# Later schedule for the chunk-state and state-to-output steps of the Mamba block, with the softplus activation moved within its slot

A Trainium2 kernel in raw Bass, reviewed for correctness before it was run.

## The reference

~~~python
import numpy as np
import jax
import jax.numpy as jnp
def _softmax(x, axis=-1):
    return jax.nn.softmax(x, axis=axis)
def _gelu(x):
    return jax.nn.gelu(x, approximate=True)
def _silu(x):
    return jax.nn.silu(x)
def _sigmoid(x):
    return jax.nn.sigmoid(x)
def _layernorm(x, axis=-1, eps=1e-05):
    m = jnp.mean(x, axis=axis, keepdims=True)
    v = jnp.var(x, axis=axis, keepdims=True)
    return (x - m) / jnp.sqrt(v + eps)
def _scatter_add(tgt, idx, src, axis=0):
    return tgt.at[idx].add(src)
def _segment_sum(src, seg, n):
    return jax.ops.segment_sum(src, seg, n)
kernel_name = 'mk_sandwich_d1_jaxref_r8_f81cf0'
def setup_inputs(seed: int=0):
    np.random.seed(seed)
    _w = jnp.asarray
    def _L0_attn_setup():
        import jax, jax.numpy as jnp
        import numpy as np
        D_MODEL = 256
        NHEADS = 32
        D_STATE = 64
        HEADDIM = D_MODEL // NHEADS
        D_INNER = D_MODEL
        D_CONV = 4
        CHUNK = 128
        BATCH = 2
        SEQLEN = 256
        CONV_DIM = D_INNER + 2 * NHEADS * D_STATE
        PROJ_DIM = 2 * D_INNER + 2 * NHEADS * D_STATE + NHEADS
        def _segsum(x):
            T = x.shape[-1]
            cs = jnp.cumsum(x, axis=-1)
            ss = cs[..., :, None] - cs[..., None, :]
            mask = jnp.tril(jnp.ones((T, T), dtype=bool))
            return jnp.where(mask, ss, -jnp.inf)
        def _ssd(X, A, B, C, block_len):
            b, l, h, p = X.shape
            c = l // block_len
            X = X.reshape(b, c, block_len, h, p)
            B = B.reshape(b, c, block_len, h, -1)
            C = C.reshape(b, c, block_len, h, -1)
            A = A.reshape(b, c, block_len, h).transpose(0, 3, 1, 2)
            A_cumsum = jnp.cumsum(A, axis=-1)
            L = jnp.exp(_segsum(A))
            Y_diag = jnp.einsum('bclhn,bcshn,bhcls,bcshp->bclhp', C, B, L, X)
            decay_states = jnp.exp(A_cumsum[..., -1:] - A_cumsum)
            states = jnp.einsum('bclhn,bhcl,bclhp->bchpn', B, decay_states, X)
            states = jnp.concatenate([jnp.zeros_like(states[:, :1]), states], axis=1)
            decay_chunk = jnp.exp(_segsum(jnp.pad(A_cumsum[..., -1], ((0, 0), (0, 0), (1, 0)))))
            new_states = jnp.einsum('bhzc,bchpn->bzhpn', decay_chunk, states)
            states = new_states[:, :-1]
            Y_off = jnp.einsum('bclhn,bchpn,bhcl->bclhp', C, states, jnp.exp(A_cumsum))
            return (Y_diag + Y_off).reshape(b, l, h, p)
        key = jax.random.key(seed)
        ks = jax.random.split(key, 6)
        s = 0.02
        return {'u': jax.random.normal(ks[0], (BATCH, SEQLEN, D_MODEL), jnp.float32), 'W_in': jax.random.normal(ks[1], (PROJ_DIM, D_MODEL), jnp.float32) * s, 'z_bias': jax.random.normal(ks[2], (D_INNER,), jnp.float32) * s, 'conv_w': jax.random.normal(ks[3], (CONV_DIM, D_CONV), jnp.float32) * s, 'conv_b': jax.random.normal(ks[4], (CONV_DIM,), jnp.float32) * s, 'D': jnp.ones((NHEADS,), jnp.float32), 'rms_w': jnp.ones((D_INNER,), jnp.float32), 'W_out': jax.random.normal(ks[5], (D_MODEL, D_INNER), jnp.float32) * s}
    _L0_attn_in = _L0_attn_setup()
    def _L0_ffn_setup():
        import jax, jax.numpy as jnp
        import numpy as np
        H = 256
        key = jax.random.key(seed)
        ks = jax.random.split(key, 10)
        s = 1.0 / np.sqrt(H)
        x = jax.random.normal(ks[0], (4, 256, H), dtype=jnp.float32)
        Wg = jax.random.uniform(ks[1], (2, H), jnp.float32, -s, s)
        W0a = jax.random.uniform(ks[2], (2 * H, H), jnp.float32, -s, s)
        b0a = jax.random.uniform(ks[3], (2 * H,), jnp.float32, -s, s)
        W0b = jax.random.uniform(ks[4], (H, 2 * H), jnp.float32, -s, s)
        b0b = jax.random.uniform(ks[5], (H,), jnp.float32, -s, s)
        W1a = jax.random.uniform(ks[6], (2 * H, H), jnp.float32, -s, s)
        b1a = jax.random.uniform(ks[7], (2 * H,), jnp.float32, -s, s)
        W1b = jax.random.uniform(ks[8], (H, 2 * H), jnp.float32, -s, s)
        b1b = jax.random.uniform(ks[9], (H,), jnp.float32, -s, s)
        return {'x': x, 'Wg': Wg, 'W0a': W0a, 'b0a': b0a, 'W0b': W0b, 'b0b': b0b, 'W1a': W1a, 'b1a': b1a, 'W1b': W1b, 'b1b': b1b}
    _L0_ffn_in = _L0_ffn_setup()
    _d = {'L0_attn_u': _L0_attn_in['u'], 'L0_attn_W_in': _L0_attn_in['W_in'], 'L0_attn_z_bias': _L0_attn_in['z_bias'], 'L0_attn_conv_w': _L0_attn_in['conv_w'], 'L0_attn_conv_b': _L0_attn_in['conv_b'], 'L0_attn_D': _L0_attn_in['D'], 'L0_attn_rms_w': _L0_attn_in['rms_w'], 'L0_attn_W_out': _L0_attn_in['W_out'], 'L0_ffn_Wg': _L0_ffn_in['Wg'], 'L0_ffn_W0a': _L0_ffn_in['W0a'], 'L0_ffn_b0a': _L0_ffn_in['b0a'], 'L0_ffn_W0b': _L0_ffn_in['W0b'], 'L0_ffn_b0b': _L0_ffn_in['b0b'], 'L0_ffn_W1a': _L0_ffn_in['W1a'], 'L0_ffn_b1a': _L0_ffn_in['b1a'], 'L0_ffn_W1b': _L0_ffn_in['W1b'], 'L0_ffn_b1b': _L0_ffn_in['b1b']}
    _x0 = _d['L0_attn_u']
    _d['L0_attn_u'] = jax.random.normal(jax.random.fold_in(jax.random.key(seed), 1), (16, 256, 256), dtype=_x0.dtype)
    del _x0
    return _d
def reference(L0_attn_u, L0_attn_W_in, L0_attn_z_bias, L0_attn_conv_w, L0_attn_conv_b, L0_attn_D, L0_attn_rms_w, L0_attn_W_out, L0_ffn_Wg, L0_ffn_W0a, L0_ffn_b0a, L0_ffn_W0b, L0_ffn_b0b, L0_ffn_W1a, L0_ffn_b1a, L0_ffn_W1b, L0_ffn_b1b):
    def _L0_attn_ref(u, W_in, z_bias, conv_w, conv_b, D, rms_w, W_out):
        import jax, jax.numpy as jnp
        import numpy as np
        D_MODEL = 256
        NHEADS = 32
        D_STATE = 64
        HEADDIM = D_MODEL // NHEADS
        D_INNER = D_MODEL
        D_CONV = 4
        CHUNK = 128
        BATCH = 2
        SEQLEN = 256
        CONV_DIM = D_INNER + 2 * NHEADS * D_STATE
        PROJ_DIM = 2 * D_INNER + 2 * NHEADS * D_STATE + NHEADS
        def _segsum(x):
            T = x.shape[-1]
            cs = jnp.cumsum(x, axis=-1)
            ss = cs[..., :, None] - cs[..., None, :]
            mask = jnp.tril(jnp.ones((T, T), dtype=bool))
            return jnp.where(mask, ss, -jnp.inf)
        def _ssd(X, A, B, C, block_len):
            b, l, h, p = X.shape
            c = l // block_len
            X = X.reshape(b, c, block_len, h, p)
            B = B.reshape(b, c, block_len, h, -1)
            C = C.reshape(b, c, block_len, h, -1)
            A = A.reshape(b, c, block_len, h).transpose(0, 3, 1, 2)
            A_cumsum = jnp.cumsum(A, axis=-1)
            L = jnp.exp(_segsum(A))
            Y_diag = jnp.einsum('bclhn,bcshn,bhcls,bcshp->bclhp', C, B, L, X)
            decay_states = jnp.exp(A_cumsum[..., -1:] - A_cumsum)
            states = jnp.einsum('bclhn,bhcl,bclhp->bchpn', B, decay_states, X)
            states = jnp.concatenate([jnp.zeros_like(states[:, :1]), states], axis=1)
            decay_chunk = jnp.exp(_segsum(jnp.pad(A_cumsum[..., -1], ((0, 0), (0, 0), (1, 0)))))
            new_states = jnp.einsum('bhzc,bchpn->bzhpn', decay_chunk, states)
            states = new_states[:, :-1]
            Y_off = jnp.einsum('bclhn,bchpn,bhcl->bclhp', C, states, jnp.exp(A_cumsum))
            return (Y_diag + Y_off).reshape(b, l, h, p)
        b, L, _ = u.shape
        proj = jnp.einsum('bld,ed->ble', u, W_in)
        xBC, z, A_log = jnp.split(proj, [CONV_DIM, CONV_DIM + D_INNER], axis=-1)
        z = z + z_bias
        A_log = -jax.nn.softplus(A_log)
        xp = jnp.pad(xBC, ((0, 0), (D_CONV - 1, 0), (0, 0)))
        conv = conv_b + sum((xp[:, w:w + L, :] * conv_w[:, w] for w in range(D_CONV)))
        xBC = jax.nn.silu(conv)
        x, Bm, Cm = jnp.split(xBC, [D_INNER, D_INNER + NHEADS * D_STATE], axis=-1)
        X = x.reshape(b, L, NHEADS, HEADDIM)
        Bm = Bm.reshape(b, L, NHEADS, D_STATE)
        Cm = Cm.reshape(b, L, NHEADS, D_STATE)
        Y = _ssd(X, A_log, Bm, Cm, CHUNK)
        Y = Y + D[None, None, :, None] * X
        y = Y.reshape(b, L, D_INNER)
        yg = y * jax.nn.silu(z)
        yn = yg * jax.lax.rsqrt(jnp.mean(yg * yg, axis=-1, keepdims=True) + 1e-05) * rms_w
        return jnp.einsum('ble,de->bld', yn, W_out)
    def _L0_ffn_ref(x, Wg, W0a, b0a, W0b, b0b, W1a, b1a, W1b, b1b):
        import jax, jax.numpy as jnp
        import numpy as np
        H = 256
        scores = jax.nn.softmax(jnp.einsum('bsh,eh->bse', x, Wg), axis=-1)
        top_expert = jnp.argmax(scores, axis=-1)
        h0 = jax.nn.gelu(jnp.einsum('bsh,fh->bsf', x, W0a) + b0a, approximate=False)
        out0 = jnp.einsum('bsf,hf->bsh', h0, W0b) + b0b
        h1 = jax.nn.relu(jnp.einsum('bsh,fh->bsf', x, W1a) + b1a)
        out1 = jnp.einsum('bsf,hf->bsh', h1, W1b) + b1b
        mask0 = (top_expert == 0).astype(x.dtype)[..., None]
        return out0 * mask0 + out1 * (1.0 - mask0)
    x = L0_attn_u
    x = x + _layernorm(_L0_attn_ref(_layernorm(x, axis=-1), L0_attn_W_in, L0_attn_z_bias, L0_attn_conv_w, L0_attn_conv_b, L0_attn_D, L0_attn_rms_w, L0_attn_W_out), axis=-1)
    x = x + _layernorm(_L0_ffn_ref(_layernorm(x, axis=-1), L0_ffn_Wg, L0_ffn_W0a, L0_ffn_b0a, L0_ffn_W0b, L0_ffn_b0b, L0_ffn_W1a, L0_ffn_b1a, L0_ffn_W1b, L0_ffn_b1b), axis=-1)
    return x
_drawn_inputs = setup_inputs
def setup_inputs(seed=0):
    import zlib
    import numpy as np
    out = dict(_drawn_inputs(seed))
    spreads = {'L0_attn_D': (1.0, 0.2), 'L0_attn_rms_w': (1.0, 0.2)}
    factors = {}
    for name, (base, spread) in spreads.items():
        noise = np.random.default_rng([zlib.crc32(name.encode()), seed]).standard_normal(out[name].shape)
        drawn = base * np.exp(spread * noise) if base else spread * noise
        out[name] = jnp.asarray(drawn.astype(out[name].dtype))
    for name, factor in factors.items():
        out[name] = (out[name] * factor).astype(out[name].dtype)
    return out
~~~

## The kernel before

This version passed the check below.

Parts that the change does not touch are left out, as marked.

~~~python
from contextlib import ExitStack
import concourse.bass as bass
import numpy as np
from concourse import mybir
F32 = mybir.dt.float32
F32R = mybir.dt.float32r
BF16 = mybir.dt.bfloat16
ALU = mybir.AluOpType
ACT = mybir.ActivationFunctionType
P = 128
BATCH, SEQ, DM = 16, 256, 256
HEADS, NSTATE, HDIM, TAPS = 32, 64, 8, 4
PAIRS = BATCH // 2
TOK = 2 * SEQ
NBC = TOK // P
KT = DM // P
XT = HEADS * HDIM // P
NT = HEADS * NSTATE // P
TILES = XT + 2 * NT
QUADS, QH, QT = 4, 8, 8
SLOTS = 2 * NT
ZA = DM + HEADS
FF = 2 * DM
FT = FF // P
EPS = 1e-5
LAG = 11
STEP = 4
GUARDS = P // STEP - 1
CSL = 3 * QH
HPT = CSL + 3 + GUARDS
def za_blocks(n):
    return {0: (0, 1), 1: (2,), 2: (3,)}.get(n, ())
def slot_jobs(n, first):
    jobs = []
    g = n - LAG
    q, u = (g % SLOTS) // QH, g % QH
    tag = "-" if g < 0 else ""
    if u == 3 and (g >= 0 or not first):
        jobs.append(f"ST{q}{tag}")
    jobs += [f"ZA{c}" for c in za_blocks(n)]
    if n == LAG:
        jobs.append("XT0")
    if u in (0, 1) and (g >= 0 or not first):
        jobs.append(f"BT{q}{u}{tag}")
    if n == LAG:
        jobs.append("XT1")
    if n in (4, 5):
        jobs.append("CST" if n == 4 else "CSK")
    if not first:
        if n == 15:
            jobs += ["YT0-", "YT1-"]
        if n in (16, 17):
            jobs.append(f"OP{n - 16}-")
    if n == SLOTS - 1:
        jobs += ["XH0+", "XH1+"]
    return jobs
JOBS = {first: sum((slot_jobs(n, first) for n in range(SLOTS)), []) for first in (True, False)}
TAIL_JOBS = ["BT30-", "BT31-", "ST3-", "YT0-", "YT1-", "OP0-", "OP1-"]
JOBS_AHEAD = KT
JOBS_FIRST, JOBS_EACH = len(JOBS[True]), len(JOBS[False])
def taker(name):
    return "act" if name[:2] in ("BT", "XT", "OP") else "dve"
def count_of(names, engine):
    return sum(taker(name) == engine for name in names)
assert JOBS_EACH % 2 == 0
LEAD = [3, 2, 2, 2, 2, 2, 2, 2]
def decays_of(n):
    return range(LEAD[(n - 1) % QH], LEAD[n % QH] + 1)
def seq(n):
    return (1, 3)[n] if n < 2 else n + XT
def lay_out():
    nx, ns = HEADS * HDIM, HEADS * NSTATE
    first = {0: 0, 2: P}
    for t in range(NT):
        first[seq(2 * t)] = nx + t * P
        first[seq(2 * t + 1)] = nx + ns + t * P
    return np.concatenate([np.arange(P) + first[m] for m in range(TILES)])
def constants():
    s = np.arange(P)
    ident = np.eye(P, dtype=np.float32)
    upto = -(s[:, None] <= s[None, :]).astype(np.float32)
    beyond = -(s[:, None] > s[None, :]).astype(np.float32)
    mats = np.stack([ident, upto, beyond], axis=1).reshape(P, 3 * P)
    pick = np.zeros((HPT, QH, NBC, P), np.float32)
    for part in range(3):
        for k in range(QH):
            pick[part * QH + k, k] = -1.0
    for r in range(GUARDS):
        pick[CSL + 3 + r, :, :, :(r + 1) * STEP] = -1e30
    marks = np.zeros((HPT - CSL, QUADS, NBC, P), np.float32)
    marks[:3] = 1.0
    for r in range(GUARDS):
        marks[3 + r, :, :, (r + 1) * STEP:(r + 2) * STEP] = 1.0
    return np.ascontiguousarray(mats), pick.reshape(HPT, QH, TOK), marks.reshape(HPT - CSL, QUADS, TOK)
def mamba_block(nc, u, w_tiles, w_za, z_bias, conv_w, conv_b, d_skip, rms_w, w_out, mats, pick, marks, cs_dram, x1_dram):
    with ExitStack() as ctx:
        def sb(name, shape, dt=F32):
            return ctx.enter_context(nc.sbuf_tensor(name, shape, dt))
        def ps(name, shape=(P, 512)):
            return ctx.enter_context(nc.psum_tensor(name, list(shape), F32))
        def sem(name):
            return ctx.enter_context(nc.semaphore(name))
        w_hi, w_lo = sb("w_hi", [P, KT, TILES * P], F32R), sb("w_lo", [P, KT, TILES * P], F32R)
        za_hi, za_lo = sb("za_hi", [P, KT, ZA], F32R), sb("za_lo", [P, KT, ZA], F32R)
        wo_hi, wo_lo = sb("wo_hi", [P, KT, DM], F32R), sb("wo_lo", [P, KT, DM], F32R)
        bc = sb("bc", [P, 2 * QT, TOK])
        xT = sb("xT", [P, XT, TOK])
        u_in = sb("u_in", [P, NBC, DM])
        u_norm = sb("u_norm", [P, NBC, DM])
        xh_hi, xh_lo = sb("xh_hi", [P, KT, TOK], F32R), sb("xh_lo", [P, KT, TOK], F32R)
        z_raw, z_silu = sb("z_raw", [P, NBC, DM]), sb("z_silu", [P, NBC, DM])
        u_res = z_raw
        x_tok = sb("x_tok", [P, NBC, DM])
        x_skip = sb("x_skip", [P, NBC, DM])
        x_dec = sb("x_dec", [P, 2, DM])
# ... lines 116 to 119 left out
        NL, NM = 4, 2
# ... lines 121 to 151 left out
        s_tfull = sem("s_tfull")
        s_tdone = {"dve": sem("s_tdone_dve"), "act": sem("s_tdone_act")}
        s_tc = sem("s_tc")
        s_proj = sem("s_proj")
# ... lines 156 to 181 left out
        def place(name, i):
            if isinstance(i, int) and i == PAIRS:
                return TAIL_JOBS.index(name)
            return JOBS[isinstance(i, int) and i == 0].index(name)
        def job(name, i):
            return jobs_before(i) + place(name, i)
# ... lines 188 to 190 left out
        def jobs_of(i):
            return TAIL_JOBS if isinstance(i, int) and i == PAIRS else JOBS[isinstance(i, int) and i == 0]
        def taken_before(engine, i):
            ahead = JOBS_AHEAD if engine == "dve" else 0
            if isinstance(i, int) and i == 0:
                return ahead
            each = count_of(JOBS[False], engine)
            return i * each + (ahead + count_of(JOBS[True], engine) - each)
        def wait_taken(eng, name, i):
            upto_it = jobs_of(i)[:place(name, i) + 1]
            eng.wait_ge(s_tdone[taker(name)], taken_before(taker(name), i) + count_of(upto_it, taker(name)))
        def wait_bank(eng, name, i):
            k = place(name, i)
            if k >= 2:
                wait_taken(eng, jobs_of(i)[k - 2], i)
            else:
                eng.wait_ge(s_tdone["dve"], taken_before("dve", i) + (k - 1))
        def flat(t):
            return t[:].rearrange("p a b -> p (a b)")
# ... lines 210 to 214 left out
        def decay_heads(n, i):
            found = []
            for d in decays_of(n):
                g = n - LAG + d
                if g >= 0:
                    found.append((i, g))
                elif not (isinstance(i, int) and i == 0):
                    found.append((i - 1, g + SLOTS))
            return found
        def tile_of(n):
            return n % (2 * QT)
        WQ = TILES * P // 2
# ... lines 227 to 229 left out
        def _(sp_):
# ... lines 231 to 247 left out
            def one_pass(i):
                first = isinstance(i, int)
                sp_.wait_ge(s_ln, i * 13 + 13)
                sp_.dma_start(u_in[:], of_pass(u_p, (i + 1) % PAIRS)).then_inc(s_u, 16)
                sp_.wait_ge(s_parts, i * 3 + 3)
                sp_.sem_inc(s_held, 1)
                if not first:
                    sp_.wait_ge(s_dstat3, i * 48)
                    sp_.sem_inc(s_held, 1)
# ... lines 257 to 260 left out
                sp_.sem_inc(s_held, 1)
                if not first:
                    sp_.wait_ge(s_d, i * SLOTS - QH)
                else:
                    sp_.wait_ge(s_pick, 48)
                early = QUADS - 1
                for part in range(3):
                    sp_.dma_start(d_stat[part * QH:(part + 1) * QH, 0:early],
                                  cs_dram[part, 0:early * QH].rearrange("(q k) n -> k q n", k=QH)).then_inc(s_dstat, 16)
                for q in range(QUADS):
                    if q == 1:
                        if not first:
                            sp_.wait_ge(s_d, i * SLOTS)
                        for part in range(3):
                            sp_.dma_start(d_stat[part * QH:(part + 1) * QH, early],
                                          cs_dram[part, early * QH:]).then_inc(s_dstat3, 16)
                    if q == 2 and not first:
                        residual(i - 1, i)
                    if q >= 2 or not first:
                        sp_.wait_ge(s_d, i * SLOTS + QH * (q - 1))
                    sp_.dma_start(d_mov[CSL:CSL + 3, q % 2],
                                  cs_dram[:, q * QH:(q + 1) * QH, :]).then_inc(s_dmov[q % 2], 16)
                    if q == 2 and not first:
                        store(i - 1)
            def residual(i, body):
# ... lines 286 to 298 left out
        def _(pe):
# ... lines 300 to 313 left out
            def project(i, m, between=lambda: None):
                if not (isinstance(i, int) and i == 0 and m < 2):
                    pe.wait_ge(s_tap0, i * TILES + m - 1)
                if m == 0:
                    pe.wait_ge(s_tdone["dve"], taken_before("dve", i))
                for k in range(KT):
                    if k:
# ... lines 321 to 330 left out
            def cumsums(i):
                t = open_job("CST", i)
                pe.wait_ge(s_sp, i + 1)
                for c in range(NBC):
                    r = nc.tensor.matmul(t[0:HEADS, c * P:(c + 1) * P], sp[:, c], upto, start=True, stop=True)
                r.then_inc(s_tfull, 1)
            def token_cumsums(i):
                t = open_job("CSK", i)
                for c in range(NBC):
                    r = nc.tensor.matmul(t[:, c * HEADS:(c + 1) * HEADS], upto if c % 2 else beyond, sp[:, c],
                                         start=True, stop=True)
                r.then_inc(s_tfull, 1)
            def x_transposes(i, x):
# ... lines 344 to 349 left out
            def decay_exponents(i, g):
# ... lines 351 to 359 left out
                for c in range(NBC):
                    r = nc.tensor.matmul(p_d[:, c * P:(c + 1) * P], d_stat[:, q, c * P:(c + 1) * P],
                                         d_mov[:, q % 2, k, c * P:(c + 1) * P], start=True, stop=True)
                r.then_inc(s_d, 1)
            def scores(i, g):
                q, k = g // QH, g % QH
                if k % 2 == 0:
                    pe.wait_ge(s_silu, i * NT + 4 * q + k // 2 + 1)
                if not (isinstance(i, int) and i == 0 and g < 2):
                    pe.wait_ge(s_m, i * SLOTS + g - 1)
                rows = slice((g % 2) * NSTATE, (g % 2 + 1) * NSTATE)
                tb = tile_of(q * QT + 2 * (k // 2))
                for c in range(NBC):
                    r = nc.tensor.matmul(p_g[g % 2][:, c * P:(c + 1) * P], bc[rows, tb, c * P:(c + 1) * P],
                                         bc[rows, tb + 1, c * P:(c + 1) * P], start=True, stop=True)
                r.then_inc(s_g, 1)
            def mix_x(i, g):
                q, k = g // QH, g % QH
                pe.wait_ge(s_m, i * SLOTS + g + 1)
                if k == 0 and not (isinstance(i, int) and i == 0 and q == 0):
                    pe.wait_ge(s_yev, i * 12 + 3 * q)
                if g == 0:
                    wait_taken(pe, "XT1", i)
                for c in range(NBC):
                    r = nc.tensor.matmul(p_y[:, c * 64 + k * HDIM:c * 64 + (k + 1) * HDIM],
                                         mixed[:, g % NM, c * P:(c + 1) * P],
                                         x_tok[:, c, g * HDIM:(g + 1) * HDIM], start=True, stop=True)
                r.then_inc(s_y, 1)
            def b_transposes(i, q, h, body, tag):
                t = open_job(f"BT{q}{h}{tag}", body)
                pe.wait_ge(s_silu, i * NT + 4 * q + 2 * h + 2)
                for j in range(2):
                    for b in range(2):
                        tb = tile_of(q * QT + 2 * (2 * h + j))
                        r = nc.tensor.transpose(t[:, (2 * j + b) * P:(2 * j + b + 1) * P],
                                                bc[:, tb, 2 * b * P:(2 * b + 1) * P], ident)
                r.then_inc(s_tfull, 1)
            def chunk_states(i, q, body, tag, pairs):
                if 0 in pairs:
                    open_job(f"ST{q}{tag}", body)
                    wait_taken(pe, f"BT{q}0{tag}", body)
                    pe.wait_ge(s_xdec, i + 1)
                if 2 in pairs:
                    wait_taken(pe, f"BT{q}1{tag}", body)
                t = p_t[bank(f"ST{q}{tag}", body)]
                for j in pairs:
                    for b in range(2):
                        a = (j % 2) * 2 + b
                        at = (2 * j + b) * 2 * HDIM
                        r = nc.tensor.matmul(t[:, at:at + 2 * HDIM], b_tok[:, j // 2, a * P:(a + 1) * P],
                                             x_dec[:, b, (q * QH + 2 * j) * HDIM:(q * QH + 2 * j + 2) * HDIM],
                                             start=True, stop=True)
                if 3 in pairs:
                    r.then_inc(s_tfull, 1)
            def y_from_state(i, q, body, tag, pairs):
                if 0 in pairs:
                    wait_taken(pe, f"ST{q}{tag}", body)
                for j in pairs:
                    for b in range(2):
                        tc_ = tile_of(q * QT + 2 * j + 1)
                        at = 256 + b * 64 + 2 * j * HDIM
                        r = nc.tensor.matmul(p_y[:, at:at + 2 * HDIM], bc[:, tc_, (2 * b + 1) * P:(2 * b + 2) * P],
                                             states[:, j, b, :], start=True, stop=True)
                r.then_inc(s_yoff, 1)
            def y_transposes(i, body):
                pe.wait_ge(s_yn, i * 4 + 4)
                for k in range(KT):
                    t = open_job(f"YT{k}-", body)
                    for c in range(NBC):
                        r = nc.tensor.transpose(t[:, c * P:(c + 1) * P], yg[:, c, k * P:(k + 1) * P], ident)
                    r.then_inc(s_tfull, 1)
            def project_out(i, h, body):
                t = open_job(f"OP{h}-", body)
                wait_taken(pe, "YT1-", body)
                for j in range(2):
                    for k in range(KT):
                        cols = slice((2 * h + j) * P, (2 * h + j + 1) * P)
                        r = split3(t[:, j * DM:(j + 1) * DM], yT_hi[:, k, cols], yT_lo[:, k, cols],
                                   wo_hi[:, k], wo_lo[:, k], k, k == KT - 1)
                r.then_inc(s_tfull, 1)
            def some_states(n, i, early, tail=False):
                now = None if tail and n >= LAG else heads_at(n, i)
                if now:
                    ii, g = now
                    q, u = g // QH, g % QH
                    tag = "-" if n - LAG < 0 else ""
                    if u in (2, 3):
                        chunk_states(ii, q, i, tag, (2 * (u - 2) + (0 if early else 1),))
                    if u >= 4 and not early:
                        y_from_state(ii, q, i, tag, (u - 4,))
            def attend(n, i, tail=False):
                ahead = [(ii, g) for ii, g in decay_heads(n, i) if not tail or ii is not i]
                for ii, g in ahead[:-1]:
                    decay_exponents(ii, g)
                now = None if tail and n >= LAG else heads_at(n, i)
                if now:
                    ii, g = now
                    q, u = g // QH, g % QH
                    tag = "-" if n - LAG < 0 else ""
                    scores(ii, g)
                some_states(n, i, False, tail)
                for ii, g in ahead[-1:]:
                    decay_exponents(ii, g)
                if n == LAG and not tail:
                    x_transposes(i, 0)
                behind = heads_at(n - 1, i)
                if behind:
                    mix_x(*behind)
                if now:
                    if u in (0, 1):
                        b_transposes(ii, q, u, i, tag)
                if n == LAG and not tail:
                    x_transposes(i, 1)
            def one_pass(i):
                first = isinstance(i, int)
                for n in range(SLOTS):
                    if n == 0:
                        attend(n, i)
                    if n < XT:
                        project(i, 2 * n)
                    project(i, seq(n), lambda: some_states(n, i, True))
                    for c in za_blocks(n):
                        project_za(i, c)
                    if n:
                        attend(n, i)
                    if n == 4:
                        cumsums(i)
                    if n == 5:
                        token_cumsums(i)
                    if not first:
                        if n == 15:
                            y_transposes(i - 1, i)
                        if n in (16, 17):
                            project_out(i - 1, n - 16, i)
                norm_transposes(i + 1, i)
            pe.wait_ge(s_const, 16 * 6)
            norm_transposes(0, None)
            pe.wait_ge(s_wsplit, 8)
# ... lines 498 to 501 left out
            for n in range(LAG + 1):
                some_states(n, PAIRS, True, tail=True)
                attend(n, PAIRS, tail=True)
            y_transposes(PAIRS - 1, PAIRS)
            project_out(PAIRS - 1, 0, PAIRS)
            project_out(PAIRS - 1, 1, PAIRS)
        @block.scalar
        def _(act):
            def newest_tap(i, m, n=None):
                if n is not None:
                    q, j = n // QT, (n % QT) // 2
                    if q >= 2 or not isinstance(i, int):
                        act.wait_ge(s_g, i * SLOTS + (q - 2) * QH + 2 * j + 2)
                        if n % 2:
                            act.wait_ge(s_yoff, i * 16 + 4 * (q - 2) + j + 1)
                    elif n == 0:
                        act.wait_ge(s_wsplit, 8)
                    dst = bc[:, tile_of(n)]
                else:
                    if m == 0 and isinstance(i, int):
                        act.wait_ge(s_const, 16 * 6)
                    elif m == 0:
                        act.wait_ge(s_tfull, jobs_before(i))
                    dst = xT[:, m // 2]
# ... lines 526 to 538 left out
            def silu_z(i):
# ... lines 540 to 544 left out
                nc.scalar.activation(z_silu[:].rearrange("p a b -> p (a b)"), z_raw[:].rearrange("p a b -> p (a b)"),
                                     ACT.Silu).then_inc(s_zsilu, 1)
            def softplus(i):
                act.wait_ge(s_abs, i + 1)
                nc.scalar.activation(a_abs[:].rearrange("p a b -> p (a b)"), a_abs[:].rearrange("p a b -> p (a b)"),
# ... lines 550 to 562 left out
                if not (isinstance(i, int) and i == 0 and g < NL):
                    act.wait_ge(s_m, i * SLOTS + g - NL + 1)
                nc.scalar.activation(decay[:, g % NL], p_d[:], ACT.Exp).then_inc(s_exp, 1)
            def copy_out(dst, t):
                nc.scalar.activation(dst, t, ACT.Copy).then_inc(s_tdone["act"], 1)
            def take(name, i):
                act.wait_ge(s_tfull, job(name, i) + 1)
                return p_t[bank(name, i)]
            def take_x(i, x):
                t = take(f"XT{x}", i)
                if not isinstance(i, int) and x == 0:
                    act.wait_ge(s_y, i * SLOTS)
                    act.wait_ge(s_xskip, i * 5)
                copy_out(x_tok[:, :, x * P:(x + 1) * P], t[:].rearrange("p (c n) -> p c n", c=NBC))
            def take_b(n, i):
                before = heads_at(n - 1, i)
                if before and before[1] % QH in (0, 1):
                    q, h = before[1] // QH, before[1] % QH
                    copy_out(b_tok[:, h], take(f"BT{q}{h}{'-' if n - 1 < LAG else ''}", i)[:])
            def take_out(i, h, body):
                if h == 0:
                    act.wait_ge(s_tfull, job("YT1-", body) + 1)
                copy_out(o_sb[:, 2 * h:2 * h + 2].rearrange("p a b -> p (a b)"), take(f"OP{h}-", body)[:])
            def rms_norm(i):
                act.wait_ge(s_rms, i + 1)
                for c in range(NBC):
                    nc.scalar.activation(yg[:, c], yg[:, c], ACT.Copy, scale=rms[:, c:c + 1]).then_inc(s_yn, 1)
            def squares(i):
                act.wait_ge(s_yg, i + 1)
                for c in range(NBC):
                    nc.scalar.activation(y_sum[:, c], yg[:, c], ACT.Square, accum_out=ss[:, c:c + 1]).then_inc(s_sq, 1)
            def one_pass(i):
                first = isinstance(i, int)
                for n in range(SLOTS):
                    if n == 0:
                        for head in decay_heads(n, i):
                            decays(*head)
                    if n < XT:
                        newest_tap(i, 2 * n)
                    newest_tap(i, seq(n), n)
                    if n % QT in (1, 2):
                        q, h = (n // QT - 1) % QUADS, n % QT - 1
                        if n > QT or not first:
                            silu_pairs(i if n > QT else i - 1, q, h)
                        if n == QT + 1:
                            silu_x(i)
                        if n == 2 * QT + 2:
                            silu_z(i)
                    for head in decay_heads(n, i) if n else []:
                        decays(*head)
                    if n == 3:
                        softplus(i)
                    if n == 12:
                        exp_cs(i)
                    if n != LAG + 1:
                        take_b(n, i)
                    if n == LAG:
                        take_x(i, 0)
                        take_b(n + 1, i)
                        take_x(i, 1)
                    if not first:
                        if n == 13:
                            squares(i - 1)
                        if n == 14:
                            rms_norm(i - 1)
                        if n in (17, 18):
                            take_out(i - 1, n - 17, i)
            one_pass(0)
            with act.Fori(1, PAIRS) as i:
                one_pass(i)
            for n in range(LAG):
                if n in (1, 2):
                    silu_pairs(PAIRS - 1, QUADS - 1, n - 1)
                for ii, g in decay_heads(n, PAIRS):
                    if ii < PAIRS:
                        decays(ii, g)
                take_b(n, PAIRS)
            squares(PAIRS - 1)
            rms_norm(PAIRS - 1)
            take_out(PAIRS - 1, 0, PAIRS)
            take_out(PAIRS - 1, 1, PAIRS)
        @block.gpsimd
        def _(pool):
            pool.memset(mhalf[:], -0.5).then_inc(s_init, 1)
            pool.memset(states[:].rearrange("p a b c -> p (a b c)"), 0.0).then_inc(s_init, 1)
            pool.dma_start(d_stat[CSL:HPT], marks).then_inc(s_pick, 16)
            for half in range(2):
                pool.dma_start(d_mov[:, half], pick).then_inc(s_pick, 16)
            pool.wait_ge(s_init, 2)
            def causal(i, g):
                pool.wait_ge(s_exp, i * SLOTS + g + 1)
                pool.sem_inc(s_held, 1)
                v = decay[:, g % NL].rearrange("p (c l) -> p c l", c=NBC)
                pool.affine_select(out=v, in_=v, compare_op=ALU.is_ge, fill=0.0, base=0,
                                   pattern=[[0, NBC], [1, P]], channel_multiplier=-1).then_inc(s_mask, 1)
            def pow_of(out, src, done, ready, value, i):
                pool.wait_ge(ready, value)
                pool.tensor_tensor(out, src, mhalf[:], ALU.pow).then_inc(done, 1)
            def gate(i):
                pool.wait_ge(s_yev, i * 12 + 12)
# ... lines 663 to 687 left out
            def one_pass(i):
                first = isinstance(i, int)
                for n in range(SLOTS):
                    for head in decay_heads(n, i):
                        causal(*head)
                    if n == 12:
                        x_decayed(i)
                        if not first:
                            gate(i - 1)
                    if n == 14:
                        x_skipped(i)
                    if not first:
                        if n == 13:
                            pow_of(rms[:], ms[:], s_rms, s_ms, i, i)
# ... lines 702 to 711 left out
            for n in range(LAG):
                for ii, g in decay_heads(n, PAIRS):
                    if ii < PAIRS:
                        causal(ii, g)
            gate(PAIRS - 1)
            pow_of(rms[:], ms[:], s_rms, s_ms, PAIRS, PAIRS)
# ... lines 718 to 720 left out
        def _(dve):
# ... lines 722 to 768 left out
            def split_job(t, hi, lo, count):
                nc.vector.tensor_copy(hi, t[:]).then_inc(s_tc, 1)
                dve.wait_ge(s_tc, count)
                nc.vector.tensor_tensor(lo, t[:], hi.bitcast(F32), ALU.subtract).then_inc(s_tdone["dve"], 1)
            def take_norm(body):
                if body is not None:
# ... lines 775 to 782 left out
            def take_za(i, c):
# ... lines 784 to 786 left out
                nc.vector.tensor_tensor(z_raw[:, c], t[:, 0:DM], zb[:], ALU.add)
                nc.vector.tensor_copy(a_log[:, c], t[:, DM:ZA]).then_inc(s_tdone["dve"], 1)
            def abs_a(i):
                wait_taken(dve, "ZA3", i)
# ... lines 791 to 798 left out
            def take_cs(i):
# ... lines 800 to 804 left out
                dve.wait_ge(s_parts, i * 3 + 1)
                nc.vector.tensor_tensor(cs_rest[:], cs, cs_parts[:, 0], ALU.subtract).then_inc(s_tdone["dve"], 1)
            def take_token_cs(i):
                wait_taken(dve, "CST", i)
                nc.vector.tensor_copy(cs_parts[:, 1], cs_rest[:]).then_inc(s_parts, 1)
                t = take("CSK", i)
                if not isinstance(i, int):
                    dve.wait_ge(s_ecs, i)
                nc.vector.tensor_copy(flat(cs_k), t[:, 0:NBC * HEADS]).then_inc(s_tdone["dve"], 1)
                dve.wait_ge(s_parts, i * 3 + 2)
                nc.vector.tensor_tensor(cs_parts[:, 2], cs_rest[:], cs_parts[:, 1], ALU.subtract).then_inc(s_parts, 1)
            def take_states(i, q, body, tag):
# ... lines 817 to 819 left out
                for e in range(2):
                    rows = slice(e * NSTATE, (e + 1) * NSTATE)
                    cols = slice(e * HDIM, (e + 1) * HDIM)
                    r = nc.vector.tensor_copy(states[rows, :, :, cols].rearrange("p a b c -> p (a b) c"),
                                              t[rows, 0:16 * HDIM].rearrange("p (a c) -> p a c", c=2 * HDIM)[:, :, cols])
                r.then_inc(s_tdone["dve"], 1)
            def taps(i, m, w):
                shift = TAPS - 1 - w
# ... lines 828 to 834 left out
                                               in1=d3[:, :, shift:], op0=ALU.mult, op1=ALU.add).then_inc(done, 1)
            def mix(i, g):
                dve.wait_ge(s_mask, i * SLOTS + g + 1)
                dve.wait_ge(s_g, i * SLOTS + g + 1)
                if not (isinstance(i, int) and i == 0 and g < NM):
                    dve.wait_ge(s_y, i * SLOTS + g - NM + 1)
                nc.vector.tensor_tensor(mixed[:, g % NM], p_g[g % 2][:], decay[:, g % NL], ALU.mult).then_inc(s_m, 1)
            def take_y(i, q):
                dve.wait_ge(s_y, i * SLOTS + (q + 1) * QH)
                dve.wait_ge(s_yoff, i * 16 + 4 * q + 4)
                dve.wait_ge(s_xskip, i * 5 + 5)
                cols = slice(q * QH * HDIM, (q + 1) * QH * HDIM)
                nc.vector.tensor_tensor(y_sum[:, :, cols], p_y[:, 0:256].rearrange("p (c n) -> p c n", c=NBC),
                                        x_skip[:, :, cols], ALU.add).then_inc(s_yev, 1)
                nc.vector.tensor_tensor(y_tmp[:].rearrange("p b (h d) -> p b h d", d=HDIM),
                                        p_y[:, 256:384].rearrange("p (b h d) -> p b h d", b=2, d=HDIM),
                                        e_cs[:, 1::2, q * QH:(q + 1) * QH].unsqueeze(3).broadcast_to([P, 2, QH, HDIM]),
                                        ALU.mult).then_inc(s_yev, 1)
                dve.wait_ge(s_yev, i * 12 + 3 * q + 2)
                nc.vector.tensor_tensor(y_sum[:, 1::2, cols], y_sum[:, 1::2, cols], y_tmp[:], ALU.add).then_inc(s_yev, 1)
            def mean_squares(i):
                dve.wait_ge(s_sq, i * 4 + 4)
                nc.vector.tensor_scalar(ms[:], ss[:], 1.0 / DM, EPS, ALU.mult, ALU.add).then_inc(s_ms, 1)
            def take_yT(i, body):
                for k in range(KT):
                    split_job(take(f"YT{k}-", body), yT_hi[:, k], yT_lo[:, k], body * 4 + (TC0 + k + 1))
            def out_stats(i, body, h):
                wait_taken(dve, f"OP{h}-", body)
                for c in (2 * h, 2 * h + 1):
                    nc.vector.bn_stats(stats2[:, c], o_sb[:, c]).then_inc(s_ln2, 1)
            def out_variance(i):
                for c in range(NBC):
                    dve.wait_ge(s_ln2, i * 9 + c + 1)
                    dve.sem_inc(s_held, 1)
                    nc.vector.bn_aggr(mv2[:, c], stats2[:, c]).then_inc(s_ln2, 1)
                dve.wait_ge(s_ln2, i * 9 + 8)
                nc.vector.tensor_scalar(ve2[:], mv2[:, :, 1], EPS, None, ALU.add).then_inc(s_ln2, 1)
            def norm_out(i, h):
                dve.wait_ge(s_ln2pow, i + 1)
                for c in (2 * h, 2 * h + 1):
                    nc.vector.tensor_scalar(o_sb[:, c], o_sb[:, c], mv2[:, c, 0:1], rstd2[:, c:c + 1],
                                            ALU.subtract, ALU.mult).then_inc(s_xn2, 1)
            def slot_jobs_done(n, i, tail=False):
                now = None if tail and n >= LAG else heads_at(n, i)
                if now:
                    ii, g = now
                    q, h = g // QH, g % QH
                    tag = "-" if n < LAG else ""
                    if h == 3:
                        take_states(ii, q, i, tag)
                behind = heads_at(n - 1, i)
                if behind and behind[1] % QH == QH - 1:
                    take_y(behind[0], behind[1] // QH)
            def one_pass(i):
                first = isinstance(i, int)
                for n in range(SLOTS):
                    now = heads_at(n, i)
                    if n == 0 and now:
                        mix(*now)
                    if n < XT:
                        if n:
                            taps(i, 2 * n - 1, 0)
                        taps(i, 2 * n, 2)
                        taps(i, 2 * n, 1)
                    m = seq(n)
                    taps(i, m - 1, 0)
                    taps(i, m, 2)
                    if n and now:
                        mix(*now)
                    if n == 4:
                        softplus_sum(i)
                    taps(i, m, 1)
                    for c in za_blocks(n):
                        take_za(i, c)
                    if n == 2:
                        abs_a(i)
                    slot_jobs_done(n, i)
                    if n == 4:
                        take_cs(i)
                    if n == 5:
                        take_token_cs(i)
                    if not first:
                        if n == 13:
                            mean_squares(i - 1)
                        if n == 15:
                            take_yT(i - 1, i)
                        if n in (18, 19):
                            out_stats(i - 1, i, n - 18)
                        if n == 19:
                            out_variance(i - 1)
                        if n in (20, 21):
                            norm_out(i - 1, n - 20)
                    if n in (24, 25):
                        norm_stats(i + 1, (0, 1) if n == 24 else (2, 3))
                    if n == 26:
                        norm_variance(i + 1)
                    if n in (27, 28):
# ... lines 932 to 944 left out
            for n in range(LAG + 1):
                if n < LAG:
                    mix(*heads_at(n, PAIRS))
                slot_jobs_done(n, PAIRS, tail=True)
            mean_squares(PAIRS - 1)
            take_yT(PAIRS - 1, PAIRS)
# ... lines 951 to 955 left out
def expert_block(nc, x1_dram, w_up, b_up, w_down, b_down, w_gate, mats, out):
    with ExitStack() as ctx:
        def sb(name, shape, dt=F32):
            return ctx.enter_context(nc.sbuf_tensor(name, shape, dt))
        def ps(name):
            return ctx.enter_context(nc.psum_tensor(name, [P, 512], F32))
        def sem(name):
            return ctx.enter_context(nc.semaphore(name))
        E = 2
        HT = E * FT
# ... lines 966 to 1045 left out
        def _(pe):
            def split3(out_, a, a2, b, b2, first, last):
                for m, (x, y) in enumerate(((a, b), (a, b2), (a2, b))):
                    r = nc.tensor.matmul(out_, x, y, start=(first and m == 0), stop=(last and m == 2))
                return r
            def transposes(i, k):
# ... lines 1052 to 1292 left out
def kernel(L0_attn_u, L0_attn_W_in, L0_attn_z_bias, L0_attn_conv_w, L0_attn_conv_b, L0_attn_D, L0_attn_rms_w,
# ... lines 1294 to 1321 left out
    arrays = {k: np.ascontiguousarray(v) for k, v in arrays.items()}
    nc = bacc.Bacc("TRN2", target_bir_lowering=False, num_devices=1)
    t = {k: nc.dram_tensor(k, v.shape, F32, kind="ExternalInput").ap() for k, v in arrays.items()}
    out = nc.dram_tensor("out", (BATCH, SEQ, DM), F32, kind="ExternalOutput").ap()
    cs_dram = nc.dram_tensor("cs_dram", (3, HEADS, TOK), BF16, kind="Internal").ap()
    x1_dram = nc.dram_tensor("x1_dram", (PAIRS, TOK, DM), F32, kind="Internal").ap()
# ... lines 1328 to 1334 left out
~~~

## The change

Each quad's chunk-state matmuls start half a slot later and finish in slot position 4, so the tensor engine is less likely to stall on the transposed B tiles. The state-to-output matmuls follow in positions 5 to 7, with the last two head pairs taken together. The job list and the vector engine's evacuation move to position 4 to match, and quad 2, whose evacuation now falls in the previous pass, gets its own wait value. On the scalar engine, softplus is issued ahead of that slot's decay exponentials so that the cumulative sums can start sooner.

~~~diff
--- before.py
+++ after.py
@@ -34,9 +34,9 @@
     jobs = []
     g = n - LAG
     q, u = (g % SLOTS) // QH, g % QH
     tag = "-" if g < 0 else ""
-    if u == 3 and (g >= 0 or not first):
+    if u == 4 and (g >= 0 or not first):
         jobs.append(f"ST{q}{tag}")
     jobs += [f"ZA{c}" for c in za_blocks(n)]
     if n == LAG:
         jobs.append("XT0")
@@ -63,8 +63,9 @@
 def count_of(names, engine):
     return sum(taker(name) == engine for name in names)
 assert JOBS_EACH % 2 == 0
 LEAD = [3, 2, 2, 2, 2, 2, 2, 2]
+STATE_STEPS = [(False, 2), (True, 3), (False, 3), (True, 4)]
 def decays_of(n):
     return range(LEAD[(n - 1) % QH], LEAD[n % QH] + 1)
 def seq(n):
     return (1, 3)[n] if n < 2 else n + XT
@@ -411,9 +412,11 @@
                                              start=True, stop=True)
                 if 3 in pairs:
                     r.then_inc(s_tfull, 1)
             def y_from_state(i, q, body, tag, pairs):
-                if 0 in pairs:
+                if 0 in pairs and q == 2:
+                    pe.wait_ge(s_tdone["dve"], taken_before("dve", body) - KT)
+                elif 0 in pairs:
                     wait_taken(pe, f"ST{q}{tag}", body)
                 for j in pairs:
                     for b in range(2):
                         tc_ = tile_of(q * QT + 2 * j + 1)
@@ -442,12 +445,12 @@
                 if now:
                     ii, g = now
                     q, u = g // QH, g % QH
                     tag = "-" if n - LAG < 0 else ""
-                    if u in (2, 3):
-                        chunk_states(ii, q, i, tag, (2 * (u - 2) + (0 if early else 1),))
-                    if u >= 4 and not early:
-                        y_from_state(ii, q, i, tag, (u - 4,))
+                    if (early, u) in STATE_STEPS:
+                        chunk_states(ii, q, i, tag, (STATE_STEPS.index((early, u)),))
+                    if u > 4 and not early:
+                        y_from_state(ii, q, i, tag, (0,) if u == 5 else (1,) if u == 6 else (2, 3))
             def attend(n, i, tail=False):
                 ahead = [(ii, g) for ii, g in decay_heads(n, i) if not tail or ii is not i]
                 for ii, g in ahead[:-1]:
                     decay_exponents(ii, g)
@@ -607,12 +610,12 @@
                         if n == QT + 1:
                             silu_x(i)
                         if n == 2 * QT + 2:
                             silu_z(i)
+                    if n == 3:
+                        softplus(i)
                     for head in decay_heads(n, i) if n else []:
                         decays(*head)
-                    if n == 3:
-                        softplus(i)
                     if n == 12:
                         exp_cs(i)
                     if n != LAG + 1:
                         take_b(n, i)
@@ -879,9 +882,9 @@
                 if now:
                     ii, g = now
                     q, h = g // QH, g % QH
                     tag = "-" if n < LAG else ""
-                    if h == 3:
+                    if h == 4:
                         take_states(ii, q, i, tag)
                 behind = heads_at(n - 1, i)
                 if behind and behind[1] % QH == QH - 1:
                     take_y(behind[0], behind[1] // QH)
~~~

## The check

The check is the build for the chip, then a run in the instruction-level simulator with its race detector on. The run must end, and the outputs must be finite and agree with the reference within bounds. The ways it can end:

A. it passes
B. a data race: two accesses to the same memory (SBUF, PSUM or DRAM) that nothing orders, a PSUM bank conflict among them
C. a semaphore race: a wait that different increments can meet, or an increment or clear that is not ordered with a wait and can change what the wait sees
D. deadlock or hang: instructions wait on each other for ever, whether the build finds the cycle, the simulator stops, or the run times out
E. NaN or inf turns up in an output or on the way
F. wrong values: finite, but they differ from the reference by more than the check allows
G. a read of memory that was never written or still holds another tile's data, or an access out of bounds
H. the build refuses the kernel: no space, an operand or instruction that the hardware rules do not allow, or a check of the builder such as low-precision accumulation
I. the chip stops the program with an error

## The review, before the run

**Slot arithmetic.** `g = n - LAG` with LAG 11 and 32 slots. Position u=4 falls at n=7 (quad 3 of the previous pass), 15, 23 and 31. Position u=5 of quad 2 is g=21, which is n=0 of the next pass.

**p_t banks and `s_tfull` order.** `STATE_STEPS` gives pair 0 late at u=2, pairs 1 and 2 at u=3, and pair 3 early at u=4.
- ST0 opens at n=13 and completes inside `project` at n=15, ahead of YT0- and YT1- in the same slot. The job list has that order.
- ST1 and ST2 have no other job between opening and completion.
- ST3- still opens at n=5 before CSK, in CST's bank, and `wait_bank` waits for CST to be taken.
- ST2 at n=31 precedes XH0+ and XH1+.
- Job counts per pass are unchanged, so the parity assertion holds.

**Quad 2 wait.** `taken_before("dve", body) - KT` drops XH0+ and XH1+, so it names the count reached when ST2 is taken. That matches `take_states` at n=31, provided the vector engine takes the next pass's norms afterwards (lines not shown). The formula also holds for the tail body.

**b_tok, x_dec, states.** The BT waits and `s_xdec` still precede the matmuls that need them. The next BT pair is transposed after the state matmuls in PE order. Pair 0 of `y_from_state` still waits for the evacuation.

**softplus.** It needs `s_abs`, produced by the vector engine at n=2. That step does not depend on the slot 3 exponentials, because decays run at least two heads ahead. Safe.

**`s_yoff`, the least trusted place.** `y_from_state` ends with `r.then_inc(s_yoff, 1)`, indented outside both loops, so each call gives one increment however many pairs it covers. The old code called it at u=4, 5, 6 and 7 with one pair each, giving four per quad and 16 per pass. The new call is `(0,) if u == 5 else (1,) if u == 6 else (2, 3)`, so there are three calls and three increments per quad. No other code shown increments `s_yoff`.

The waits still count four:
- `take_y`: `dve.wait_ge(s_yoff, i * 16 + 4 * q + 4)`
- `newest_tap`: `act.wait_ge(s_yoff, i * 16 + 4 * (q - 2) + j + 1)`

Trace of pass 0:
- PE calls `y_from_state` for quad 0 at n=16, 17 and 18, so `s_yoff` is 3.
- The vector engine at n=19 finishes its taps and mix(8). It then enters `take_y(0, 0)` and waits for `s_yoff >= 4`.
- The next possible increment is quad 1 at u=5, which is n=24 on PE.
- PE at n=20 passes `project` (tap 0 of tile 20 was done at n=19) and `scores(9)`. It then reaches `mix_x` for g=8, k=0, which runs `pe.wait_ge(s_yev, i * 12 + 3 * q)`, that is 3.
- `s_yev` is incremented only by `take_y`, after the wait that is stuck.

PE waits for the vector engine to evacuate quad 0, while the vector engine waits for an increment that PE could only give four slots later. Neither moves. The other engines then stop behind `s_m`, `s_tap0` and `s_g`. This is the unsatisfiable-wait class that the Trainium skill's "Debugging Trainium Hangs" lists first.

**Anything earlier?** Up to n=19 of pass 0 there is no unordered access. ST0's bank waits for XT1 to be taken, BT11 waits for ST0, and `p_y` is written only by PE. Shapes, dtypes and start flags are unchanged, so the build has nothing new to refuse. Numerics never come into play, because no output of the block is reached.

Chances: A 2%, B 1%, C 2%, D 92%, E 0.5%, F 1%, G 0.5%, H 0.5%, I 0.5%.

Forecast: D.

## The result

The version deadlocked.

~~~text
DeadlockException: Deadlock detected!
simulate(): machine quiescent with 22 timeline(s) still parked — deadlock:
  core 0 I-2525: parked on SemWait { wait: SyncWait { sync_type: semaphore, id: 115, ant_name: Some("s_proj"), wait_mode: sem_ge_imm, wait_value: Some(24), wait_reg: None }, receive_overhead_ns: 8 }
  core 0 I-2527: parked on DeviceAcquire { device: Engine { engine: Activation, component: WAIT_STAGE }, role: OTHER, parts: DeviceParts { mask: 65535, mode: 0 } }
  core 0 I-3249: parked on SemWait { wait: SyncWait { sync_type: semaphore, id: 135, ant_name: Some("s_exp"), wait_mode: sem_ge_imm, wait_value: Some(13), wait_reg: None }, receive_overhead_ns: 8 }
  core 0 I-3792: parked on SemWait { wait: SyncWait { sync_type: semaphore, id: 142, ant_name: Some("s_yoff"), wait_mode: sem_ge_imm, wait_value: Some(4), wait_reg: None }, receive_overhead_ns: 11 }
  core 0 I-588: parked on DeviceAcquire { device: Engine { engine: PE, component: WAIT_STAGE }, role: OTHER, parts: DeviceParts { mask: 65535, mode: 0 } }
  core 0 I-588: parked on SemWait { wait: SyncWait { sync_type: semaphore, id: 143, ant_name: Some("s_yev"), wait_mode: sem_ge_imm, wait_value: Some(3), wait_reg: None }, receive_overhead_ns: 29 }
  core 0 I-589: parked on DeviceAcquire { device: Engine { engine: PE, component: WAIT_STAGE }, role: OTHER, parts: DeviceParts { mask: 65535, mode: 0 } }
  core 0 I-590: parked on DeviceAcquire { device: Engine { engine: PE, component: WAIT_STAGE }, role: OTHER, parts: DeviceParts { mask: 65535, mode: 0 } }
  core 0 I-591: parked on DeviceAcquire { device: Engine { engine: PE, component: WAIT_STAGE }, role: OTHER, parts: DeviceParts { mask: 65535, mode: 0 } }
  core 0 I-593: parked on DeviceAcquire { device: Engine { engine: PE, component: WAIT_STAGE }, role: OTHER, parts: DeviceParts { mask: 65535, mode: 0 } }
  core 0 I-87: parked on SemWait { wait: SyncWait { sync_type: semaphore, id: 134, ant_name: Some("s_d"), wait_mode: sem_ge_imm, wait_value: Some(16), wait_reg: None }, receive_overhead_ns: 0 }
  Core 0: PE waits for DVE, DVE waits for PE.
  The program has branches, so an instruction said to be still to come may never run.
  Core 0: PE is stuck at I-588 (Matmult, kernel.py:385): s_yev (Sem143) is 0 and must be >= 3. DVE I-3793 (TensorTensor, kernel.py:850) would add 1, but comes 1 instruction after I-3792, where DVE is stuck; 23 more instructions would add to it.
[cut]
~~~

## The repair

A later version passed the same check. Against the failing version:

~~~diff
--- before.py
+++ after.py
@@ -417,19 +417,19 @@
                     pe.wait_ge(s_tdone["dve"], taken_before("dve", body) - KT)
                 elif 0 in pairs:
                     wait_taken(pe, f"ST{q}{tag}", body)
                 for j in pairs:
                     for b in range(2):
                         tc_ = tile_of(q * QT + 2 * j + 1)
                         at = 256 + b * 64 + 2 * j * HDIM
                         r = nc.tensor.matmul(p_y[:, at:at + 2 * HDIM], bc[:, tc_, (2 * b + 1) * P:(2 * b + 2) * P],
                                              states[:, j, b, :], start=True, stop=True)
-                r.then_inc(s_yoff, 1)
+                    r.then_inc(s_yoff, 1)
             def y_transposes(i, body):
                 pe.wait_ge(s_yn, i * 4 + 4)
                 for k in range(KT):
                     t = open_job(f"YT{k}-", body)
                     for c in range(NBC):
                         r = nc.tensor.transpose(t[:, c * P:(c + 1) * P], yg[:, c, k * P:(k + 1) * P], ident)
                     r.then_inc(s_tfull, 1)
             def project_out(i, h, body):
                 t = open_job(f"OP{h}-", body)
~~~

## Why

**The lines.** The change edits the call that finishes each quad's state-to-output product:

`y_from_state(ii, q, i, tag, (0,) if u == 5 else (1,) if u == 6 else (2, 3))`

Before the change, `if u >= 4` called it four times per quad with one pair each. After it, `if u > 4` calls it three times, and the last call covers two pairs. In `y_from_state` the line `r.then_inc(s_yoff, 1)` stands after both loops, so it counts calls, not pairs. Each quad now gives 3 increments instead of 4.

The waits were left alone and still count pairs: `dve.wait_ge(s_yoff, i * 16 + 4 * q + 4)` in `take_y`, and `4 * (q - 2) + j + 1` in `newest_tap`.

**Counting pass 0.** With `g = n - LAG`, quad 0 has u = 5, 6, 7 at n = 16, 17, 18, so PE raises `s_yoff` to 3.

- DVE, slot n=19: `mix` for head 8 comes first. Then `slot_jobs_done` sees head 7 behind it and enters `take_y(0, 0)`. That waits for `s_yoff >= 4`, and its increments of `s_yev` come after the wait.
- PE, slot n=20: after `project` and `scores` for head 9, `mix_x` for head 8 has k = 0 and q = 1. It runs `pe.wait_ge(s_yev, i * 12 + 3 * q)`, which is 3.
- PE's next increment of `s_yoff` is quad 1 at u=5. That is n=24, behind the `mix_x` of n=20.

So DVE's wait in `take_y` needs a PE instruction placed after the `mix_x` of n=20, and that `mix_x` needs a DVE instruction placed after the wait in `take_y`. This is the tool's cycle: PE at I-588 with `s_yev` 0 and 3 needed, DVE at I-3792 on `s_yoff` 4, and I-3793 one instruction behind it.

The "23 more" also fits. The code emits eight `take_y` calls (two in pass 0, four in the loop body, two in the tail) with three increments each. That is 24, less I-3793.

**The other parked engines** follow from these two. Pool's `s_exp >= 13` is head 12, which ACT issues at n=21. The load queue's `s_d >= 16` is the q = 3 wait of `one_pass`, and PE has issued heads 0 to 11. ACT's `s_proj >= 24` fits slot n=21, but its line is left out.

**The repair** indents `r.then_inc(s_yoff, 1)` into the loop over `j`. The calls then give 1, 1 and 2 increments, 4 per quad and 16 per pass, as the waits count. It is a cure. Each increment sits on the last matmul of its own pair, so `newest_tap` again learns that pair j's C tile has been read, and the fourth increment again means that the whole quad has been written.

**Unrelated lines.** The repair keeps `STATE_STEPS`, `u == 4` in the job list, `h == 4` in `slot_jobs_done`, the quad 2 wait with `- KT`, and the earlier `softplus`. The repaired version passed with all of them, so none of them causes the hang.

**Not settled.** The message as printed does not give the value of `s_yoff`; 3 is counted from the code. Keeping the increment outside the loop and adding `len(pairs)` would restore the totals by count, but the Trainium skill's "Trainium Kernel Development and Optimization" has compute semaphores increment by 1; not run.

## On a chip

The same hang would be expected on a chip, because the waits and increments are in the program and the missing increment stands behind PE's own wait. This rests on the code and on the Trainium skill's "Debugging Trainium Hangs", which names unsatisfiable semaphore waits as a cause of hangs; no chip run is shown.

## The review in hindsight

The review was right, in both letter and cause. The deciding step was to look at where the increment sits: "indented outside both loops, so each call gives one increment however many pairs it covers". It then set three calls against waits that count four. It went on to find PE's next increment at n=24 and the PE wait on `s_yev` at n=20. That turned a short count into a cycle with the exact semaphores and values the tool reports.

There is one small flaw. "The other engines then stop behind `s_m`, `s_tap0` and `s_g`" was not traced. The printed lines show the other engines' waits on `s_proj` 24, `s_exp` 13 and `s_d` 16. Following ACT into n=21 and Pool to head 12 would have given the first two of these. The forecast does not depend on it.

The safe findings on the job order, the quad 2 wait and `softplus` are borne out, since the repaired version keeps those lines and passed.

## What to carry to other kernels

When a change merges or splits calls to a helper that increments a semaphore, count the increments per call and compare the total with every wait on that semaphore, including waits on engines the change does not touch. Look at the indentation of `then_inc`: after a loop it counts calls, inside it counts items. If the count falls short, find the producer's next increment and check whether the producer first waits on the consumer; here that closed the cycle in the first pass.
